# Main loop rescheduled so that each turn copies out and stores its own quad, with the v product opening the last accumulator of every quad

A Trainium2 kernel in raw Bass, reviewed for correctness before it was run.

## The reference

~~~python
import numpy as np
import jax
import jax.numpy as jnp
def _softmax(x, axis=-1):
    return jax.nn.softmax(x, axis=axis)
def _gelu(x):
    return jax.nn.gelu(x, approximate=True)
def _silu(x):
    return jax.nn.silu(x)
def _sigmoid(x):
    return jax.nn.sigmoid(x)
def _layernorm(x, axis=-1, eps=1e-05):
    m = jnp.mean(x, axis=axis, keepdims=True)
    v = jnp.var(x, axis=axis, keepdims=True)
    return (x - m) / jnp.sqrt(v + eps)
def _scatter_add(tgt, idx, src, axis=0):
    return tgt.at[idx].add(src)
def _segment_sum(src, seg, n):
    return jax.ops.segment_sum(src, seg, n)
kernel_name = 'mk_cond_resid_d4_seqx_r4_8ca259'
def setup_inputs(seed: int=0):
    np.random.seed(seed)
    _w = jnp.asarray
    def _rec_inputs():
        import jax
        import jax.numpy as jnp
        _rk = jax.random.key(seed)
        x = -0.000125 + 0.9999 * jax.random.normal(jax.random.fold_in(_rk, 1), (64, 64, 512), jnp.float32)
        _lenS = 64 - jax.random.randint(jax.random.fold_in(_rk, 7), (64,), 0, max(1, 64 // 4) + 1, jnp.int32)
        _lenS2 = 64 - jax.random.randint(jax.random.fold_in(_rk, 8), (64,), 0, max(1, 64 // 4) + 1, jnp.int32)
        itok_B_0_3 = jax.random.randint(jax.random.fold_in(_rk, 11), (64,), 0, 4, jnp.int32)
        itok_B_0_6 = jax.random.randint(jax.random.fold_in(_rk, 12), (64,), 0, 7, jnp.int32)
        itok_B_0_7 = jax.random.randint(jax.random.fold_in(_rk, 13), (64,), 0, 8, jnp.int32)
        itok_B_1_198 = jax.random.randint(jax.random.fold_in(_rk, 14), (64,), 1, 199, jnp.int32)
        return (x, itok_B_0_3, itok_B_0_6, itok_B_0_7, itok_B_1_198)
    x, itok_B_0_3, itok_B_0_6, itok_B_0_7, itok_B_1_198 = _rec_inputs()
    def _L0_cond_setup():
        import jax, jax.numpy as jnp
        import numpy as np
        B, S, D_IN, D_OUT, R, E = (8, 512, 512, 512, 16, 4)
        key = jax.random.key(seed)
        ks = jax.random.split(key, 7)
        x = jax.random.normal(ks[0], (B, S, D_IN), dtype=jnp.float32)
        W_base = jax.random.normal(ks[1], (D_OUT, D_IN), dtype=jnp.float32) * 0.02
        Wt = jax.random.normal(ks[2], (D_IN, D_IN), dtype=jnp.float32) * 0.02
        A = jax.random.normal(ks[3], (E, R, D_IN), dtype=jnp.float32) * 0.02
        B_w = jax.random.normal(ks[4], (E, D_OUT, R), dtype=jnp.float32) * 0.02
        Wp = jax.random.normal(ks[5], (D_OUT, D_OUT), dtype=jnp.float32) * 0.02
        scaling = jnp.ones((E,), dtype=jnp.float32)
        adapter_idx = jax.random.randint(ks[6], (B,), 0, E)
        return {'x': x, 'W_base': W_base, 'Wt': Wt, 'A': A, 'B_w': B_w, 'Wp': Wp, 'scaling': scaling, 'adapter_idx': adapter_idx}
    _L0_cond_all = _L0_cond_setup()
    _L0_cond_in = {k: v for k, v in _L0_cond_all.items() if k in ('W_base', 'Wt', 'A', 'B_w', 'Wp', 'scaling')}
    del _L0_cond_all
    def _L1_cond_setup():
        import jax, jax.numpy as jnp
        import numpy as np
        B, T, D_IN, D_OUT = (16, 512, 512, 512)
        N_ADAPTERS, RANK = (8, 16)
        key = jax.random.key(seed)
        k_x, k_w, k_a, k_b, k_s, k_idx = jax.random.split(key, 6)
        x = jax.random.normal(k_x, (B, T, D_IN), dtype=jnp.float32)
        W = jax.random.normal(k_w, (D_OUT, D_IN), dtype=jnp.float32) * (1.0 / np.sqrt(D_IN))
        A = jax.random.normal(k_a, (N_ADAPTERS, RANK, D_IN), dtype=jnp.float32) * 0.02
        Bm = jax.random.normal(k_b, (N_ADAPTERS, D_OUT, RANK), dtype=jnp.float32) * 0.02
        scalings = jnp.ones((N_ADAPTERS,), dtype=jnp.float32)
        adapter_idx = jax.random.randint(k_idx, (B,), 0, N_ADAPTERS, dtype=jnp.int32)
        return {'x': x, 'W': W, 'A': A, 'Bm': Bm, 'scalings': scalings, 'adapter_idx': adapter_idx}
    _L1_cond_all = _L1_cond_setup()
    _L1_cond_in = {k: v for k, v in _L1_cond_all.items() if k in ('W', 'A', 'Bm', 'scalings')}
    del _L1_cond_all
    def _L2_cond_setup():
        import jax, jax.numpy as jnp
        import numpy as np
        B, C, D, T, N_SUBJECTS = (128, 64, 64, 512, 8)
        key = jax.random.key(seed)
        kx, ks, kw = jax.random.split(key, 3)
        x = jax.random.normal(kx, (B, C, T), dtype=jnp.float32)
        subjects = jax.random.randint(ks, (B,), 0, N_SUBJECTS, dtype=jnp.int64)
        weights = jax.random.normal(kw, (N_SUBJECTS, C, D), dtype=jnp.float32) * (1.0 / C ** 0.5)
        return {'x': x, 'subjects': subjects, 'weights': weights}
    _L2_cond_all = _L2_cond_setup()
    _L2_cond_in = {k: v for k, v in _L2_cond_all.items() if k in ('weights',)}
    del _L2_cond_all
    def _L3_cond_setup():
        import jax, jax.numpy as jnp
        import numpy as np
        B, C, T = (128, 64, 512)
        S, D = (200, 64)
        key = jax.random.key(seed)
        k1, k2, k3 = jax.random.split(key, 3)
        x = jax.random.normal(k1, (B, C, T), dtype=jnp.float32)
        conditions = jax.random.randint(k2, (B,), 0, S, dtype=jnp.int64)
        weights = jax.random.normal(k3, (S, C, D), dtype=jnp.float32) / jnp.sqrt(jnp.float32(C))
        return {'x': x, 'conditions': conditions, 'weights': weights}
    _L3_cond_all = _L3_cond_setup()
    _L3_cond_in = {k: v for k, v in _L3_cond_all.items() if k in ('weights',)}
    del _L3_cond_all
    return {'x': x, 'itok_B_0_3': itok_B_0_3, 'itok_B_0_6': itok_B_0_6, 'itok_B_0_7': itok_B_0_7, 'itok_B_1_198': itok_B_1_198, 'L0_cond_W_base': _L0_cond_in['W_base'], 'L0_cond_Wt': _L0_cond_in['Wt'], 'L0_cond_A': _L0_cond_in['A'], 'L0_cond_B_w': _L0_cond_in['B_w'], 'L0_cond_Wp': _L0_cond_in['Wp'], 'L0_cond_scaling': _L0_cond_in['scaling'], 'L1_cond_W': _L1_cond_in['W'], 'L1_cond_A': _L1_cond_in['A'], 'L1_cond_Bm': _L1_cond_in['Bm'], 'L1_cond_scalings': _L1_cond_in['scalings'], 'L2_cond_weights': _L2_cond_in['weights'], 'L3_cond_weights': _L3_cond_in['weights']}
def reference(x, itok_B_0_3, itok_B_0_6, itok_B_0_7, itok_B_1_198, L0_cond_W_base, L0_cond_Wt, L0_cond_A, L0_cond_B_w, L0_cond_Wp, L0_cond_scaling, L1_cond_W, L1_cond_A, L1_cond_Bm, L1_cond_scalings, L2_cond_weights, L3_cond_weights):
    import jax
    import jax.numpy as jnp
    def _L0_cond_ref(x, W_base, Wt, A, B_w, Wp, scaling, adapter_idx):
        import jax, jax.numpy as jnp
        import numpy as np
        B, S, D_IN, D_OUT, R, E = (8, 512, 512, 512, 16, 4)
        base = jnp.einsum('bsi,oi->bso', x, W_base)
        h = jnp.einsum('bsi,ji->bsj', x, Wt)
        Ab = A[adapter_idx]
        Bb = B_w[adapter_idx]
        sc = scaling[adapter_idx]
        z = jnp.einsum('bsj,brj->bsr', h, Ab)
        l = jnp.einsum('bsr,bor->bso', z, Bb)
        lora_out = jnp.einsum('bso,po->bsp', l, Wp) * sc[:, None, None]
        return base + lora_out
    def _L1_cond_ref(x, W, A, Bm, scalings, adapter_idx):
        import jax, jax.numpy as jnp
        import numpy as np
        B, T, D_IN, D_OUT = (16, 512, 512, 512)
        N_ADAPTERS, RANK = (8, 16)
        H = jnp.einsum('btd,od->bto', x, W)
        A_b = A[adapter_idx]
        B_b = Bm[adapter_idx]
        s_b = scalings[adapter_idx]
        xa = jnp.einsum('btd,brd->btr', x, A_b)
        delta = jnp.einsum('btr,bor->bto', xa, B_b)
        delta = jax.lax.stop_gradient(delta * s_b[:, None, None])
        return H + delta
    def _L2_cond_ref(x, subjects, weights):
        import jax, jax.numpy as jnp
        import numpy as np
        B, C, D, T, N_SUBJECTS = (128, 64, 64, 512, 8)
        w = weights[subjects]
        out = jnp.einsum('bct,bcd->bdt', x, w)
        return out
    def _L3_cond_ref(x, conditions, weights):
        import jax, jax.numpy as jnp
        import numpy as np
        B, C, T = (128, 64, 512)
        S, D = (200, 64)
        w = weights[conditions]
        return jnp.einsum('bct,bcd->bdt', x, w)
    x = x + _L0_cond_ref(x, L0_cond_W_base, L0_cond_Wt, L0_cond_A, L0_cond_B_w, L0_cond_Wp, L0_cond_scaling, itok_B_0_3)
    x = x + _L1_cond_ref(x, L1_cond_W, L1_cond_A, L1_cond_Bm, L1_cond_scalings, itok_B_0_6)
    x = x + _L2_cond_ref(x, itok_B_0_7, L2_cond_weights)
    x = x + _L3_cond_ref(x, itok_B_1_198, L3_cond_weights)
    return x
_drawn_inputs = setup_inputs
def setup_inputs(seed=0):
    import zlib
    import numpy as np
    out = dict(_drawn_inputs(seed))
    spreads = {'L0_cond_scaling': (1.0, 0.6), 'L1_cond_scalings': (1.0, 0.6)}
    factors = {'L0_cond_Wt': 8.0,
     'L0_cond_A': 8.0,
     'L0_cond_B_w': 8.0,
     'L0_cond_Wp': 8.0,
     'L0_cond_W_base': 5.857}
    for name, (base, spread) in spreads.items():
        noise = np.random.default_rng([zlib.crc32(name.encode()), seed]).standard_normal(out[name].shape)
        drawn = base * np.exp(spread * noise) if base else spread * noise
        out[name] = jnp.asarray(drawn.astype(out[name].dtype))
    for name, factor in factors.items():
        out[name] = (out[name] * factor).astype(out[name].dtype)
    return out
~~~

## The kernel before

This version passed the check below.

Parts that the change does not touch are left out, as marked.

~~~python
from contextlib import ExitStack
import concourse.bass as bass
from concourse import mybir
ALU = mybir.AluOpType
ACT = mybir.ActivationFunctionType
F32 = mybir.dt.float32
F32R = mybir.dt.float32r
I32 = mybir.dt.int32
PART = 128
BATCH = 64
SEQ = 64
D = 512
RANK = 16
E0 = 4
E1 = 8
E2 = 8
E3 = 200
KC = D // PART
PAIRS = BATCH * SEQ // PART
QUAD = 4
QUADS = PAIRS // QUAD
R0 = E0 * RANK
R1 = E1 * RANK
EF = E0 * E1
ZR = 4 * RANK
def wait(eng, sem, value):
    if not isinstance(value, int) or value > 0:
        eng.wait_ge(sem, value)
def build(nc, x, e0_ids, e1_ids, e2_ids, e3_ids, w_base, w_t, a0, b0, w_p, s0, w1, a1, b1, s1, w2, w3, out):
    ctx = ExitStack()
    with ctx:
        def sb(name, shape, dt=F32, of=ctx):
            return of.enter_context(nc.sbuf_tensor(name, shape, dt))
        def sem(name):
            return ctx.enter_context(nc.semaphore(name))
        v_table = nc.dram_tensor("v_table", [R0 + R1, D], F32, kind="Internal").ap()
# ... lines 37 to 43 left out
        ef_code = sb("ef_code", [1, PAIRS], I32)
        g_code = sb("g_code", [1, QUADS], I32)
        lane = sb("lane", [PART, PAIRS], I32)
        lane64 = sb("lane64", [PART, PAIRS], I32)
# ... lines 48 to 51 left out
        ef_ids = sb("ef_ids", [PART, 3, BATCH])
        v_rows = sb("v_rows", [PART, 2, QUADS], I32)
        first = ExitStack()
        w1_sb = sb("w1_sb", [PART, KC, D], of=first)
        wp_sb = sb("wp_sb", [PART, KC, D], of=first)
        first.close()
        g01 = sb("g01", [PART, 2, KC, D], F32R)
        second = ExitStack()
        wb_sb = sb("wb_sb", [PART, KC, D], of=second)
        wt_sb = sb("wt_sb", [PART, KC, D], of=second)
        second.close()
        u_sel = [sb(f"u_sel{n}", [PART, KC, 2, ZR // 2]) for n in range(2)]
        v_sel = sb("v_sel", [PART, 2, D])
        o_sb = sb("o_sb", [PART, QUAD, D])
        y_all = [sb(f"y_all{n}", [PART, KC, PART]) for n in range(2)]
        third = ExitStack()
        wpT = sb("wpT", [PART, KC, D], of=third)
        third.close()
        yy = [sb(f"yy{u}", [PART, KC, 2, PART], F32R) for u in range(QUAD)]
        wb = sb("wb", [PART, 2, KC, D], F32R)
# ... lines 72 to 100 left out
        y_ps = ctx.enter_context(nc.psum_tensor("y_ps", [PART, 2, D], F32))
        o_ps = [ctx.enter_context(nc.psum_tensor(f"o_ps{n}", [PART, D], F32)) for n in range(QUAD)]
        z_ps = ctx.enter_context(nc.psum_tensor("z_ps", [PART, D], F32))
        p_ps = ctx.enter_context(nc.psum_tensor("p_ps", [PART, D], F32))
        bank = [y_ps[:, 0, :], p_ps[:, :], y_ps[:, 1, :], o_ps[2][:, :],
                o_ps[0][:, :], o_ps[1][:, :], z_ps[:, :], o_ps[3][:, :]]
        ones_set = sem("ones_set")
        ident_set = sem("ident_set")
# ... lines 109 to 134 left out
        v_done = sem("v_done")
        o_done, o_set, o_set_dve = sem("o_done"), sem("o_set"), sem("o_set_dve")
        o_out = [sem(f"o_out{h}") for h in range(2)]
        x_rows = x.rearrange("(n b) s d -> n (b s) d", b=2).rearrange("n p d -> p n d")
        out_rows = out.rearrange("(n b) s d -> n (b s) d", b=2).rearrange("n p d -> p n d")
        w3_flat = w3.rearrange("e c d -> (e c) d")
        ORDER = {"g1_0": 0, "g1_1": 1, "g1_2": 2, "g1_3": 6, "wpT_0": 0, "wpT_1": 1, "wpT_2": 2, "wpT_3": 6,
# ... lines 142 to 144 left out
        ACT_STEPS = ["g1_0", "wb_high_0", "g1_1", "wb_high_1", "g1_2", "g1_3", "wb_high_2", "wb_high_3",
# ... lines 146 to 148 left out
        DVE_STEPS = ["g1_0", "wb_low_0", "g1_1", "wb_low_1", "g1_2", "g1_3", "wb_low_2", "wb_low_3",
# ... lines 150 to 153 left out
        ACT_DONE = {name: n + 1 for n, name in enumerate(ACT_STEPS)}
        DVE_DONE = {name: n + 1 for n, name in enumerate(DVE_STEPS)}
# ... lines 156 to 167 left out
        def _(sp):
# ... lines 169 to 188 left out
            sp.dma_start(s1_sb[:, :], s1.partition_broadcast(PART)).then_inc(b1_in, 16)
            sp.dma_start(b1_sb[:, :, :, :], b1.rearrange("e (p s) r -> p e s r", s=KC)).then_inc(b1_in, 16)
            for n, t in enumerate((e0_ids, e1_ids, e2_ids)):
                rows = PART if n < 2 else 1
                sp.dma_start(ids[0:rows, n, :], t.partition_broadcast(rows)).then_inc(ids_in, 16)
            def load(i, h):
                wait(sp, y_done, QUAD * (i - 1) + 2 * h + 2)
                sp.dma_start(x_raw[:, 2 * h:2 * h + 2, :],
                             x_rows[:, bass.ds(QUAD * i + 2 * h, 2), :]).then_inc(x_in[h], 16)
            def store_last(u):
                if u == 1:
                    sp.wait_ge(o_set_dve, 2 * (QUADS - 1) + 1)
                else:
                    sp.wait_ge(o_set, 2 * (QUADS - 1) + (u + 1) // 2 + 1)
                sp.dma_start(out_rows[:, PAIRS - QUAD + u, :], o_sb[:, u, :]).then_inc(o_out[u // 2], 16)
            def store(i, h):
                sp.wait_ge(o_set, 2 * i + h + 1)
                sp.wait_ge(o_set_dve, 2 * i + h + 1)
                sp.dma_start(out_rows[:, bass.ds(QUAD * i + 2 * h, 2), :],
                             o_sb[:, 2 * h:2 * h + 2, :]).then_inc(o_out[h], 16)
            for h in range(2):
                load(0, h)
            sp.wait_ge(setup_act, ACT_DONE["v1"])
            sp.dma_start(v_table[R0:, :], v1[:, :]).then_inc(table_out, 16)
            sp.wait_ge(setup_act, ACT_DONE["v0g1"])
            sp.dma_start(v_table[0:R0, :], v0g1[:, :]).then_inc(table_out, 16)
            load(1, 0)
            load(1, 1)
            load(2, 0)
            def turn(i, loads=2):
                for h in range(2):
                    store(i - 1, h)
                    if loads > h:
                        load(i + 1 + h, 1 - h)
            with sp.Fori(1, QUADS - 2) as i:
                turn(i)
            turn(QUADS - 2, 1)
            turn(QUADS - 1, 0)
            for u in range(QUAD):
                store_last(u)
            for h in range(2):
                sp.wait_ge(o_out[h], 16 * (QUADS - 1) + 32)
        @block.gpsimd
        def _(pool):
            nc.gpsimd.memset(ident[:, :], 0.0).then_inc(ones_set, 1)
            nc.gpsimd.iota(lane[:, :], pattern=[[0, PAIRS]], base=0, channel_multiplier=1).then_inc(iota_set, 1)
            nc.gpsimd.memset(owner[:, :], 1.0).then_inc(ones_set, 1)
            pool.wait_ge(ones_set, 2)
            nc.gpsimd.affine_select(out=ident[:, :], in_=ident[:, :], compare_op=ALU.not_equal, fill=1.0,
                                    base=0, pattern=[[-1, PART]], channel_multiplier=1).then_inc(ident_set, 1)
            nc.gpsimd.affine_select(out=owner[:, :], in_=owner[:, :], compare_op=ALU.is_ge, fill=0.0,
                                    base=0, pattern=[[-RANK, E1]], channel_multiplier=1).then_inc(ones_set, 1)
            pool.wait_ge(ones_set, 3)
            nc.gpsimd.affine_select(out=owner[:, :], in_=owner[:, :], compare_op=ALU.is_ge, fill=0.0,
                                    base=RANK - 1, pattern=[[RANK, E1]], channel_multiplier=-1).then_inc(ident_set, 1)
            def gather_w3(pairs):
                for j in pairs:
                    pool.indirect_dma_start(
                        out=w3_all[:, j, :], out_offset=None, in_=w3_flat,
                        in_offset=bass.IndirectOffsetOnAxis(ap=w3_rows[:, j:j + 1], axis=0)
                    ).then_inc(w3_in[min(j // QUAD, 2)], 16)
            def fetch_v(i):
                wait(pool, v_done, 2 * QUAD * i)
                for h in range(2):
                    pool.indirect_dma_start(
# ... lines 254 to 287 left out
            fetch_v(0)
            for i in range(QUADS):
                for h in range(2):
                    to, part = next_half(i, h)
                    if to < QUADS:
                        if h == 0 and i > 0:
                            fetch_v(i)
                        pool.wait_ge(z_done, 2 * i + h + 1)
                        for u in range(2 * part, 2 * part + 2):
                            place_u(to, u)
                    if h == 0 and i < QUADS - 2:
                        pool.wait_ge(w3_plus, i + 2)
                        gather_w3(range(QUAD * (i + 2), QUAD * (i + 3)))
        @block.scalar
        def _(act):
# ... lines 303 to 324 left out
            read("v0T", v0T[:, 0, :, :, :], bank_of("v0T")[:, 0:KC * R0].rearrange("p (k r) -> p k r", k=KC)
                 .unsqueeze(2).to_broadcast([PART, KC, 2, R0]))
            read("v1", v1[:, :].rearrange("p (n s) -> p s n", s=KC),
                 bank_of("v1").rearrange("p (s n) -> p s n", s=KC))
            read("gu1T", gu1T[:, :], bank_of("gu1T"))
            act.wait_ge(setup_dve, DVE_DONE["cross"])
            high(cross[:, 0, :], cross_all[:, :, :, :].rearrange("p f e r -> p (f e r)"))
            read("v0g1", v0g1[:, :], bank_of("v0g1")[0:R0, :])
            read("gu1", gu1[:, :, :, :].rearrange("p k f r -> p (k f r)"), bank_of("gu1"))
            def high_y(i, u):
                act.wait_ge(yf_set, QUAD * i + u + 1)
                wait(act, o_done, QUAD * (i - 1) + u + 1)
                nc.scalar.activation(yy[u][:, :, 0, :], y_all[u % 2][:, :, :], ACT.Copy).then_inc(yh_set, 1)
            def copy_p(i):
                act.wait_ge(p_done, 2 * QUAD * (i + 1))
                wait(act, y_done, QUAD * i)
                nc.scalar.activation(p_now[:, :, :], p_ps[:, 0:QUAD * SEQ].rearrange("p (n d) -> p n d", d=SEQ),
                                     ACT.Copy).then_inc(p_set, 1)
            def copy_z(i, h):
                act.wait_ge(z_done, 2 * i + h + 1)
                wait(act, v_done, 2 * QUAD * i)
                nc.scalar.activation(z[:, h, :], z_ps[:, 0:SEQ], ACT.Copy).then_inc(z_set, 1)
            def copy_out(i, u):
                act.wait_ge(v_done, 2 * QUAD * (i + 1))
                wait(act, o_out[u // 2], 16 * i)
                nc.scalar.activation(o_sb[:, u, :], o_ps[u][:, :], ACT.Copy).then_inc(o_set, 1)
            def turn(i, first=False):
                if not first:
                    for u in (0, 2):
                        copy_out(i - 1, u)
                copy_z(i, 0)
                if not first:
                    copy_p(i + 1)
                for u in range(2, QUAD):
                    high_y(i, u)
                copy_z(i, 1)
                if first:
                    copy_p(1)
                for u in range(2):
                    high_y(i + 1, u)
            read("u0", u_tab[:, :, 0:E0, :].rearrange("p k e r -> p k (e r)"),
                 bank_of("u0")[:, 0:KC * R0].rearrange("p (k r) -> p k r", k=KC))
            copy_p(0)
            high_y(0, 0)
            for t in range(KC):
                read(f"g01_{t}", g01[:, 0, t, :], bank_of(f"g01_{t}"))
                if t == 0:
                    high_y(0, 1)
            turn(0, first=True)
            with act.Fori(1, QUADS - 1) as i:
                turn(i)
            for u in (0, 2):
                copy_out(QUADS - 2, u)
            copy_z(QUADS - 1, 0)
            for u in range(2, QUAD):
                high_y(QUADS - 1, u)
            copy_z(QUADS - 1, 1)
            for u in (0, 2):
                copy_out(QUADS - 1, u)
            act.wait_ge(o_done, PAIRS)
            act.wait_ge(o_out[1], 16 * (QUADS - 1))
            nc.scalar.activation(o_sb[:, QUAD - 1, :], o_ps[QUAD - 1][:, :], ACT.Copy).then_inc(o_set, 1)
        @block.vector
        def _(dve):
            def link(ins):
                steps[0] += 1
                ins.then_inc(code_step, 1)
                dve.wait_ge(code_step, steps[0])
            steps = [0]
            def find_w3_rows():
                dve.wait_ge(e3_in, 16)
                dve.wait_ge(iota_set, 1)
                for b in range(2):
                    half = slice(SEQ * b, SEQ * b + SEQ)
                    link(nc.vector.tensor_scalar(lane64[half, :], lane[half, :], float(-SEQ * b), None, ALU.add))
                    last = nc.vector.scalar_tensor_tensor(
                        out=w3_rows[half, :], in0=ids[half, 3, :].rearrange("p (j b) -> p b j", b=2)[:, b],
                        scalar=float(SEQ), in1=lane64[half, :], op0=ALU.mult, op1=ALU.add)
                    if b == 0:
                        link(last)
                last.then_inc(rows_set, 1)
            def find_row_shift():
                dve.wait_ge(iota_set, 1)
                even = owner[:, :].rearrange("p (j two) -> p two j", two=2)[:, 0]
                link(nc.vector.tensor_tensor(is_e2[:, :], even[:, 0:2], even[:, 2:4], ALU.add))
                link(nc.vector.tensor_tensor(is_e[:, :], is_e2[:, 0:1], is_e2[:, 1:2], ALU.add))
                for g in range(4):
                    rows = slice(2 * RANK * g, 2 * RANK * g + 2 * RANK)
                    link(nc.vector.scalar_tensor_tensor(
                        out=row_shift[rows, :], in0=is_e[rows, :], scalar=float(RANK - R0), in1=lane[rows, 0:1],
                        op0=ALU.mult, op1=ALU.add))
                    link(nc.vector.tensor_scalar(row_shift[rows, :], row_shift[rows, :],
                                                 float(R0 - RANK - 2 * RANK * g), None, ALU.add))
            def find_v_rows():
                link(nc.vector.tensor_tensor(ef_ids[:, 0, :], ids[:, 0, :], ids[:, 1, :], ALU.subtract))
                link(nc.vector.tensor_tensor(ef_ids[:, 1, :], ef_ids[:, 0, :],
                                             is_e[:, :].to_broadcast([PART, BATCH]), ALU.mult))
                link(nc.vector.tensor_tensor(ef_ids[:, 2, :], ef_ids[:, 1, :], ids[:, 1, :], ALU.add))
                for g in range(4):
                    rows = slice(2 * RANK * g, 2 * RANK * g + 2 * RANK)
                    step = 5 - 2 * (g % 2)
                    pick = ef_ids[rows, 2, :].rearrange("p (i c) -> p c i", i=QUADS)[:, g:g + step + 1:step]
                    nc.vector.scalar_tensor_tensor(
                        out=v_rows[rows, :, :], in0=pick, scalar=float(RANK),
                        in1=row_shift[rows, :].unsqueeze(2).to_broadcast([2 * RANK, 2, QUADS]),
                        op0=ALU.mult, op1=ALU.add).then_inc(v_rows_set, 1)
            def scale(n, b_in, b_sb, b_by, s_sb):
                dve.wait_ge(b_in, 32)
                nc.vector.tensor_tensor(b_by[:, :, :, :].rearrange("p s e r -> p e s r"), b_sb[:, :, :, :],
                                        s_sb[:, :].unsqueeze(2).unsqueeze(3).to_broadcast([PART, n, KC, RANK]),
                                        ALU.mult).then_inc(b_scaled, 1)
            def read(name, dst, src, in1, op):
                dve.wait_ge(setup_ps, place[name] + 1)
                nc.vector.tensor_tensor(dst, src, in1, op).then_inc(setup_dve, 1)
            def low(dst, src, high, ready):
                dve.wait_ge(setup_act, ACT_DONE[ready])
                nc.vector.tensor_tensor(dst, src, high.bitcast(F32), ALU.subtract).then_inc(setup_dve, 1)
            def read_low(name, dst, src, high):
                dve.wait_ge(setup_act, ACT_DONE[name])
                read(name, dst, src, high.bitcast(F32), ALU.subtract)
            def low_wb(k):
                low(wb[:, 1, k, :], wb_sb[:, k, :], wb[:, 0, k, :], f"wb_high_{k}")
            def low_g1(k):
                read_low(f"g1_{k}", g1[:, 1, k, :], bank_of(f"g1_{k}"), g1[:, 0, k, :])
            dve.wait_ge(ident_set, 2)
            for b in range(2):
                half = slice(SEQ * b, SEQ * b + SEQ)
                nc.vector.tensor_copy(ident2[half, :], ident[half, half]).then_inc(ident2_set, 1)
                nc.vector.tensor_copy(fold[half, :], ident[half, half]).then_inc(ident2_set, 1)
            nc.vector.tensor_tensor(owner0[:, :], owner[:, 0:E0], owner[:, E0:], ALU.add).then_inc(ident2_set, 1)
            find_row_shift()
            for k in range(2):
# ... lines 457 to 464 left out
            def copy(name, dst, src):
                dve.wait_ge(setup_ps, place[name] + 1)
                nc.vector.tensor_copy(dst, src).then_inc(setup_dve, 1)
            for s in range(1, KC, 2):
                copy(f"wpT_{s}", wpT[:, s, :], bank_of(f"wpT_{s}"))
# ... lines 470 to 478 left out
            read_low("v0T", v0T[:, 1, :, :, :], bank_of("v0T")[:, 0:KC * R0].rearrange("p (k r) -> p k r", k=KC)
                     .unsqueeze(2).to_broadcast([PART, KC, 2, R0]), v0T[:, 0, :, :, :])
            dve.wait_ge(ids_in, 48)
            link(nc.vector.scalar_tensor_tensor(out=code_part[:, 0, :], in0=ids[0:1, 1, :], scalar=float(E0),
                                                in1=ids[0:1, 0, :], op0=ALU.mult, op1=ALU.add))
            ef = code_part[:, 0, :].rearrange("p (j b) -> p b j", b=2)
            link(nc.vector.scalar_tensor_tensor(out=ef_code[:, :], in0=ef[:, 1], scalar=float(E0 * E1),
                                                in1=ef[:, 0], op0=ALU.mult, op1=ALU.add))
            src, step_of = ids[0:1, 2, :], float(E2)
            for to in (code_part[:, 1, 0:BATCH // 2], code_part[:, 2, 0:BATCH // 4], g_code[:, :]):
                two = src.rearrange("p (j b) -> p b j", b=2)
                last = nc.vector.scalar_tensor_tensor(out=to, in0=two[:, 1], scalar=step_of, in1=two[:, 0],
                                                      op0=ALU.mult, op1=ALU.add)
                src, step_of = to, step_of * step_of
                if to.shape[1] > QUADS:
                    link(last)
            last.then_inc(code_set, 1)
            find_v_rows()
            dve.wait_ge(ident2_set, 5)
            read("cross", cross_all[:, :, :, :],
                 bank_of("cross")[:, 0:R1].rearrange("p (f r) -> p f r", r=RANK)
# ... lines 500 to 502 left out
            def copy_y(i, u):
                dve.wait_ge(y_done, QUAD * i + u // 2 * 2 + 2)
                wait(dve, z_done, 2 * i + u // 2)
                wait(dve, yl_set, QUAD * i + u - 1)
                nc.vector.tensor_copy(y_all[u % 2][:, :, :].rearrange("p k (b t) -> p b k t", b=2),
                                      y_of(u)).then_inc(yf_set, 1)
            def low_y(i, u):
                dve.wait_ge(yh_set, QUAD * i + u + 1)
                wait(dve, o_done, QUAD * (i - 1) + u + 1)
                nc.vector.tensor_tensor(yy[u][:, :, 1, :], y_all[u % 2][:, :, :],
                                        yy[u][:, :, 0, :].bitcast(F32), ALU.subtract).then_inc(yl_set, 1)
            def add_w3(i):
                if isinstance(i, int) and i < 2:
                    dve.wait_ge(w3_in[i], 16 * QUAD)
                else:
                    dve.wait_ge(w3_in[2], 16 * QUAD * (i - 1))
                wait(dve, p_done, 2 * QUAD * i)
                nc.vector.tensor_tensor(w3_now[:, :, :], w3_all[:, bass.ds(QUAD * i, QUAD), :], ident2[:, :].unsqueeze(1).to_broadcast([PART, QUAD, SEQ]),
                                        ALU.add).then_inc(w3_plus, 1)
            def load_g(i):
                return dve.value_load(g_code[0:1, bass.ds(i, 1)], min_val=0, max_val=E2 ** (2 * QUAD) - 1)
            def place_w2(i):
                wait(dve, p_done, 2 * QUAD * i)
                code = load_g(i)
                for u in range(QUAD):
                    for b in range(2):
                        g = (code >> (3 * (2 * u + b))) & (E2 - 1)
                        rows = slice(SEQ * b, SEQ * b + SEQ)
                        nc.vector.tensor_copy(w2_sel[rows, u, :],
                                              w2T[rows, bass.ds(g, 1), :].rearrange("p a c -> p (a c)")
                                              ).then_inc(w2_placed, 1)
            def copy_out(i, u):
                dve.wait_ge(v_done, 2 * QUAD * (i + 1))
                wait(dve, o_out[u // 2], 16 * i)
                nc.vector.tensor_copy(o_sb[:, u, :], o_ps[u][:, :]).then_inc(o_set_dve, 1)
            def pass_y(i, h):
                for u in range(2 * h, 2 * h + 2):
                    copy_y(i, u)
                for u in range(2 * h, 2 * h + 2):
                    low_y(i, u)
            def turn(i, first=False, ahead=True, more=True):
                if not first:
                    for u in (1, 3):
                        copy_out(i - 1, u)
                pass_y(i, 1)
                if ahead:
                    place_w2(i + 2)
                if more:
                    pass_y(i + 1, 0)
                if ahead:
                    add_w3(i + 2)
            add_w3(0)
            dve.wait_ge(setup_dve, DVE_DONE["w2T"])
            dve.wait_ge(code_set, 1)
            place_w2(0)
            dve.wait_ge(setup_act, ACT_DONE["gu1"])
            for k in range(KC):
                read(f"up_{k}", u_tab[:, k, E0:, :].rearrange("p (f e) r -> p f e r", f=E1),
                     bank_of(f"up_{k}").rearrange("p (f e r) -> p f e r", f=E1, e=E0),
                     gu1[:, k, :, :].unsqueeze(2).to_broadcast([PART, E1, E0, RANK]), ALU.add)
            def low_g01(t):
                read_low(f"g01_{t}", g01[:, 1, t, :], bank_of(f"g01_{t}"), g01[:, 0, t, :])
            place_w2(1)
            add_w3(1)
            for u in range(2):
                copy_y(0, u)
            low_y(0, 0)
            low_g01(0)
            low_y(0, 1)
            for t in range(1, KC):
                low_g01(t)
            turn(0, first=True)
            with dve.Fori(1, QUADS - 2) as i:
                turn(i)
            turn(QUADS - 2, ahead=False)
            turn(QUADS - 1, ahead=False, more=False)
            copy_out(QUADS - 1, 1)
        @block.tensor
        def _(pe):
            def free_bank(name):
                last = None
                for before in list(ORDER)[:place[name]]:
                    if ORDER[before] == ORDER[name]:
                        last = before
                if last in ACT_DONE:
                    pe.wait_ge(setup_act, ACT_DONE[last])
                if last in DVE_DONE:
                    pe.wait_ge(setup_dve, DVE_DONE[last])
            def mm(dst, lhsT, rhs, start, stop):
                return nc.tensor.matmul(dst, lhsT, rhs, start=start, stop=stop)
            def product(dst, lhsT, rhs, chunks=KC):
                for k in range(chunks):
                    for a, b in ((0, 0), (0, 1), (1, 0)):
                        last = mm(dst, lhsT(a, k), rhs(b, k), k == 0 and a == b == 0, k == chunks - 1 and a == 1)
                return last
            def flip(name, src, chunks, rows=PART):
                for k in range(chunks):
                    last = nc.tensor.transpose(bank_of(name)[:, rows * k:rows * k + rows],
                                               src[:, PART * k:PART * k + PART], ident[0:rows, 0:rows])
                last.then_inc(setup_ps, 1)
            def g01_part(k, t, parts):
                for a, b in parts:
                    last = mm(bank_of(f"g01_{t}"), wb[:, a, k, PART * t:PART * t + PART], g1[:, b, k, :],
                              k == 0 and a == b == 0, k == KC - 1 and a == 1)
                return last
            def g01_step(k):
# ... lines 609 to 613 left out
                for t in range(KC):
                    last = g01_part(k, t, ((0, 1), (1, 0)) if k == 0 else ((0, 0), (0, 1), (1, 0)))
                    if k == KC - 1:
                        last.then_inc(setup_ps, 1)
            def keep_warm(count):
                for _ in range(count):
                    nc.tensor.transpose(o_ps[3][:, 0:PART], ident[:, :], ident[:, :])
            pe.wait_ge(ident_set, 1)
            keep_warm(16)
# ... lines 623 to 671 left out
            pe.wait_ge(setup_dve, DVE_DONE["a1T"])
            product(bank_of("gu1T"), lambda a, k: a1T[:, a, k, :], lambda b, k: wb[:, b, k, :]).then_inc(setup_ps, 1)
            free_bank("cross")
            pe.wait_ge(setup_dve, DVE_DONE["v0T"])
            product(bank_of("cross")[:, 0:R1], lambda a, k: v0T[:, a, k, :, :].rearrange("p t r -> p (t r)"),
                    lambda b, k: a1T[:, b, k, :]).then_inc(setup_ps, 1)
            free_bank("v0g1")
            pe.wait_ge(setup_dve, DVE_DONE["g1_3"])
            product(bank_of("v0g1")[0:R0, :], lambda a, k: v0T[:, a, k, 0, :],
                    lambda b, k: g1[:, b, k, :]).then_inc(setup_ps, 1)
            def token_ready(i):
                pe.wait_ge(w2_placed, 2 * QUAD * (i + 1))
                pe.wait_ge(w3_plus, i + 1)
                wait(pe, p_set, i)
            def token_mix(i):
                for u in range(QUAD):
                    for b in range(2):
                        rows = slice(SEQ * b, SEQ * b + SEQ)
                        mm(p_ps[rows, SEQ * u:SEQ * u + SEQ], w2_sel[rows, u, :], w3_now[rows, u, :],
                           True, True).then_inc(p_done, 1)
            def mix_ready(i, h):
                pe.wait_ge(x_in[h], 16 * (i + 1))
                pe.wait_ge(p_set, i + 1)
            def mix(h):
                for u in range(2 * h, 2 * h + 2):
                    for k in range(KC):
                        for half in range(2):
                            to = slice(SEQ * half, SEQ * half + SEQ)
                            col = D // 2 * (u % 2) + SEQ * k
                            d = PART * k + SEQ * half
                            for b in range(2):
                                rows = slice(SEQ * b, SEQ * b + SEQ)
                                last = mm(y_ps[to, b, col:col + SEQ], x_raw[rows, u, d:d + SEQ], p_now[rows, u, :],
                                          True, True)
                    last.then_inc(y_done, 1)
            def bank_free(i, u):
                wait(pe, o_set if u % 2 == 0 else o_set_dve, 2 * (i - 1) + u // 2 + 1)
            def apply(i, u, ready=None, first=False, behind_v=False):
                if not behind_v:
                    bank_free(i, u)
                pe.wait_ge(yl_set, QUAD * i + u + 1)
                for k in range(KC):
                    if first:
                        pe.wait_ge(setup_dve, DVE_DONE[f"g01_{k}"])
                    mm(o_ps[u][:, :], yy[u][:, k, 0, :], g01[:, 0, k, :], k == 0 and not behind_v, False)
                    mm(o_ps[u][:, :], yy[u][:, k, 0, :], g01[:, 1, k, :], False, False)
                    if k == KC - 1 and ready is not None:
                        ready()
                    last = mm(o_ps[u][:, :], yy[u][:, k, 1, :], g01[:, 0, k, :], False, behind_v and k == KC - 1)
                last.then_inc(o_done, 1)
            def close_ready(i, h):
                pe.wait_ge(z_set, 2 * i + h + 1)
                pe.wait_ge(v_in, 16 * 2 * (i + 1))
            def close(last=False):
                for u in range(QUAD):
                    opens = last and u == QUAD - 1
                    for b in range(2):
                        rows, to = z_rows(u, b), slice(SEQ * b, SEQ * b + SEQ)
                        mm(o_ps[u][to, :], z[rows, u // 2, :], v_sel[rows, u // 2, :],
                           opens, not opens).then_inc(v_done, 1)
            def reduce_ready(i, h):
                pe.wait_ge(yf_set, QUAD * i + 2 * h + 2)
                pe.wait_ge(u_placed, 4 * (QUAD * i + 2 * h + 2))
                wait(pe, z_set, 2 * i + h)
            def reduce(h):
                for k in range(KC):
                    for u in range(2 * h, 2 * h + 2):
                        for b in range(2):
                            done = mm(z_ps[z_rows(u, b), 0:SEQ], u_sel[u % 2][:, k, b, :],
                                      y_all[u % 2][:, k, SEQ * b:SEQ * b + SEQ], k == 0, k == KC - 1)
                done.then_inc(z_done, 1)
            def turn(i, first=False, last=False):
                reduce_ready(i, 0)
                if not first and not last:
                    token_ready(i + 1)
                reduce(0)
                if not first and not last:
                    token_mix(i + 1)
                apply(i, 0, lambda: mix_ready(i, 1), first)
                mix(1)
                apply(i, 1)
                reduce_ready(i, 1)
                if first:
                    token_ready(1)
                reduce(1)
                if first:
                    token_mix(1)
                if last:
                    def v_ready():
                        bank_free(i, QUAD - 1)
                        close_ready(i, 1)
                    apply(i, 2, v_ready)
                    close(last=True)
                    apply(i, 3, behind_v=True)
                else:
                    apply(i, 2, lambda: mix_ready(i + 1, 0))
                    mix(0)
                    apply(i, 3, lambda: close_ready(i, 1))
                    close()
            free_bank("gu1")
            pe.wait_ge(setup_act, ACT_DONE["gu1T"])
            flip("gu1", gu1T, KC)
            free_bank("u0")
            pe.wait_ge(setup_dve, DVE_DONE["u0T"])
            pe.wait_ge(ident2_set, 5)
            for k in range(KC):
                last = mm(bank_of("u0")[:, R0 * k:R0 * k + R0], u0T[:, PART * k:PART * k + PART], fold[:, :], True, True)
            last.then_inc(setup_ps, 1)
            pe.wait_ge(setup_dve, DVE_DONE["cross_low"])
            for k in range(KC):
                free_bank(f"up_{k}")
                for b in range(2):
                    last = mm(bank_of(f"up_{k}"), u0T[:, PART * k:PART * k + PART], cross[:, b, :], b == 0, b == 1)
                last.then_inc(setup_ps, 1)
            pe.wait_ge(setup_dve, DVE_DONE["up_0"])
            token_ready(0)
            token_mix(0)
            g01_step(2)
            pe.wait_ge(setup_dve, DVE_DONE["up_3"])
            mix_ready(0, 0)
            mix(0)
            g01_step(3)
            turn(0, first=True)
            with pe.Fori(1, QUADS - 1) as i:
                turn(i)
            turn(QUADS - 1, last=True)
_INS = ['x', 'itok_B_0_3', 'itok_B_0_6', 'itok_B_0_7', 'itok_B_1_198',
        'L0_cond_W_base', 'L0_cond_Wt', 'L0_cond_A', 'L0_cond_B_w', 'L0_cond_Wp', 'L0_cond_scaling',
        'L1_cond_W', 'L1_cond_A', 'L1_cond_Bm', 'L1_cond_scalings', 'L2_cond_weights', 'L3_cond_weights']
def kernel(**inputs):
# ... lines 802 to 804 left out
    from concourse.bass_utils import run_bass_kernel_spmd as _run
    nc = _bacc.Bacc("TRN2", target_bir_lowering=False, num_devices=1)
    arrays, args = {}, []
    for name in _INS:
        a = _np.ascontiguousarray(inputs[name])
        arrays[f"in_{name}_dram"] = a
        args.append(nc.dram_tensor(f"in_{name}_dram", a.shape, _mybir.dt.from_np(a.dtype), kind="ExternalInput").ap())
    args.append(nc.dram_tensor("out_dram", (BATCH, SEQ, D), F32, kind="ExternalOutput").ap())
# ... lines 813 to 816 left out
~~~

## The change

Every quad now follows the schedule that only the last quad used. The tensor engine runs `close()` before the fourth `apply`, so banks 0 to 2 of `o_ps` finish early and bank 3 is opened by the v product and completed by `apply(i, 3, behind_v=True)`. The scalar and vector engines copy the results of quad `i` out inside turn `i` instead of turn `i + 1`. The sync engine stores quad `i` in the same turn, between the prefetches of the coming x halves, so the special prologue and tail code goes away.

~~~diff
--- before.py
+++ after.py
@@ -211,20 +211,17 @@
             sp.wait_ge(setup_act, ACT_DONE["v1"])
             sp.dma_start(v_table[R0:, :], v1[:, :]).then_inc(table_out, 16)
             sp.wait_ge(setup_act, ACT_DONE["v0g1"])
             sp.dma_start(v_table[0:R0, :], v0g1[:, :]).then_inc(table_out, 16)
-            load(1, 0)
-            load(1, 1)
-            load(2, 0)
             def turn(i, loads=2):
                 for h in range(2):
-                    store(i - 1, h)
                     if loads > h:
                         load(i + 1 + h, 1 - h)
+                    store(i, h)
+            turn(0)
             with sp.Fori(1, QUADS - 2) as i:
                 turn(i)
             turn(QUADS - 2, 1)
-            turn(QUADS - 1, 0)
             for u in range(QUAD):
                 store_last(u)
             for h in range(2):
                 sp.wait_ge(o_out[h], 16 * (QUADS - 1) + 32)
@@ -347,22 +344,22 @@
             def copy_out(i, u):
                 act.wait_ge(v_done, 2 * QUAD * (i + 1))
                 wait(act, o_out[u // 2], 16 * i)
                 nc.scalar.activation(o_sb[:, u, :], o_ps[u][:, :], ACT.Copy).then_inc(o_set, 1)
-            def turn(i, first=False):
-                if not first:
-                    for u in (0, 2):
-                        copy_out(i - 1, u)
+            def turn(i, last=False, first=False):
                 copy_z(i, 0)
-                if not first:
+                if not first and not last:
                     copy_p(i + 1)
                 for u in range(2, QUAD):
                     high_y(i, u)
                 copy_z(i, 1)
                 if first:
                     copy_p(1)
-                for u in range(2):
-                    high_y(i + 1, u)
+                for u in (0, 2):
+                    copy_out(i, u)
+                if not last:
+                    for u in range(2):
+                        high_y(i + 1, u)
             read("u0", u_tab[:, :, 0:E0, :].rearrange("p k e r -> p k (e r)"),
                  bank_of("u0")[:, 0:KC * R0].rearrange("p (k r) -> p k r", k=KC))
             copy_p(0)
             high_y(0, 0)
@@ -372,16 +369,9 @@
                     high_y(0, 1)
             turn(0, first=True)
             with act.Fori(1, QUADS - 1) as i:
                 turn(i)
-            for u in (0, 2):
-                copy_out(QUADS - 2, u)
-            copy_z(QUADS - 1, 0)
-            for u in range(2, QUAD):
-                high_y(QUADS - 1, u)
-            copy_z(QUADS - 1, 1)
-            for u in (0, 2):
-                copy_out(QUADS - 1, u)
+            turn(QUADS - 1, last=True)
             act.wait_ge(o_done, PAIRS)
             act.wait_ge(o_out[1], 16 * (QUADS - 1))
             nc.scalar.activation(o_sb[:, QUAD - 1, :], o_ps[QUAD - 1][:, :], ACT.Copy).then_inc(o_set, 1)
         @block.vector
@@ -539,17 +529,20 @@
                 for u in range(2 * h, 2 * h + 2):
                     copy_y(i, u)
                 for u in range(2 * h, 2 * h + 2):
                     low_y(i, u)
-            def turn(i, first=False, ahead=True, more=True):
-                if not first:
-                    for u in (1, 3):
-                        copy_out(i - 1, u)
+            def copy_last(i):
+                dve.wait_ge(o_done, QUAD * (i + 1))
+                wait(dve, o_out[1], 16 * i)
+                nc.vector.tensor_copy(o_sb[:, QUAD - 1, :], o_ps[QUAD - 1][:, :]).then_inc(o_set_dve, 1)
+            def turn(i, ahead=True, more=True):
                 pass_y(i, 1)
                 if ahead:
                     place_w2(i + 2)
+                copy_out(i, 1)
                 if more:
                     pass_y(i + 1, 0)
+                    copy_last(i)
                 if ahead:
                     add_w3(i + 2)
             add_w3(0)
             dve.wait_ge(setup_dve, DVE_DONE["w2T"])
@@ -570,14 +563,13 @@
             low_g01(0)
             low_y(0, 1)
             for t in range(1, KC):
                 low_g01(t)
-            turn(0, first=True)
+            turn(0)
             with dve.Fori(1, QUADS - 2) as i:
                 turn(i)
             turn(QUADS - 2, ahead=False)
             turn(QUADS - 1, ahead=False, more=False)
-            copy_out(QUADS - 1, 1)
         @block.tensor
         def _(pe):
             def free_bank(name):
                 last = None
@@ -721,11 +713,11 @@
                 last.then_inc(o_done, 1)
             def close_ready(i, h):
                 pe.wait_ge(z_set, 2 * i + h + 1)
                 pe.wait_ge(v_in, 16 * 2 * (i + 1))
-            def close(last=False):
+            def close():
                 for u in range(QUAD):
-                    opens = last and u == QUAD - 1
+                    opens = u == QUAD - 1
                     for b in range(2):
                         rows, to = z_rows(u, b), slice(SEQ * b, SEQ * b + SEQ)
                         mm(o_ps[u][to, :], z[rows, u // 2, :], v_sel[rows, u // 2, :],
                            opens, not opens).then_inc(v_done, 1)
@@ -755,20 +747,18 @@
                     token_ready(1)
                 reduce(1)
                 if first:
                     token_mix(1)
-                if last:
-                    def v_ready():
-                        bank_free(i, QUAD - 1)
-                        close_ready(i, 1)
-                    apply(i, 2, v_ready)
-                    close(last=True)
-                    apply(i, 3, behind_v=True)
-                else:
-                    apply(i, 2, lambda: mix_ready(i + 1, 0))
+                def v_ready():
+                    bank_free(i, QUAD - 1)
+                    close_ready(i, 1)
+                    if not last:
+                        mix_ready(i + 1, 0)
+                apply(i, 2, v_ready)
+                close()
+                if not last:
                     mix(0)
-                    apply(i, 3, lambda: close_ready(i, 1))
-                    close()
+                apply(i, 3, behind_v=True)
             free_bank("gu1")
             pe.wait_ge(setup_act, ACT_DONE["gu1T"])
             flip("gu1", gu1T, KC)
             free_bank("u0")
~~~

## The check

The check is the build for the chip, then a run in the instruction-level simulator with its race detector on. The run must end, and the outputs must be finite and agree with the reference within bounds. The ways it can end:

A. it passes
B. a data race: two accesses to the same memory (SBUF, PSUM or DRAM) that nothing orders, a PSUM bank conflict among them
C. a semaphore race: a wait that different increments can meet, or an increment or clear that is not ordered with a wait and can change what the wait sees
D. deadlock or hang: instructions wait on each other for ever, whether the build finds the cycle, the simulator stops, or the run times out
E. NaN or inf turns up in an output or on the way
F. wrong values: finite, but they differ from the reference by more than the check allows
G. a read of memory that was never written or still holds another tile's data, or an access out of bounds
H. the build refuses the kernel: no space, an operand or instruction that the hardware rules do not allow, or a check of the builder such as low-precision accumulation
I. the chip stops the program with an error

## The review, before the run

QUADS is 8, QUAD is 4, and every quad loads two x halves.

**x loads (least trusted place).** `turn(i)` on the sync engine calls `load(i + 1 + h, 1 - h)`, which is `load(i+1, 1)` and then `load(i+2, 0)`.
- The old code issued `load(1, 0)`, `load(1, 1)` and `load(2, 0)` by hand before starting at `turn(1)`.
- The new code deletes all three and adds `turn(0)`, which issues only `load(1, 1)` and `load(2, 0)`.
- The loop over 1..5 issues (2..6, 1) and (3..7, 0), and `turn(6, 1)` issues (7, 1).
- Half 1 is therefore loaded for quads 0..7, but half 0 only for 0 and 2..7. Nothing issues `load(1, 0)`. The omitted sync lines come before `load` is defined and are unchanged.

**Effect in trip 0.**
- The tensor engine reaches `apply(0, 2, v_ready)`. Both `bank_free` thresholds are 0 and skipped. `close_ready(0, 1)` needs `z_set` 2 and `v_in` 32, which arrive.
- Then `mix_ready(1, 0)` waits for `x_in[0]` at 32. Only `load(0, 0)` has run, so it stands at 16.
- The sync engine passes `load(1, 1)` (`y_done` at 4) and enters `store(0, 0)`, waiting for `o_set` at 1. `load(2, 0)`, the next increment of `x_in[0]`, stands behind that store.
- `o_set` comes from the scalar engine's `copy_out(0, 0)`, which waits for `v_done` at 8.
- `v_done` comes from `close()`, which the tensor engine issues only after `v_ready`.
- The cycle is tensor → `x_in[0]` → sync → `o_set` → scalar → `v_done` → tensor. The vector engine stops in `copy_out(0, 1)` on the same `v_done`.
- Putting `load(2, 0)` ahead of the store would not break the cycle. It waits for `y_done` at 6, which the blocked `mix(0)` of quad 1 must supply. It would also bring the wrong quad's data.

**Checked and found sound otherwise.**
- Bank 3 accumulation: `close()` opens it with start on partitions 0–63 and 64–127. These are separate quadrants, so neither start clears the other's written bits, as the PSUM page of the Trainium skill describes. `apply(..., behind_v=True)` never starts and ends with stop.
- Bank 3 reuse: `bank_free(i, 3)` wants `o_set_dve` at 2i, which `copy_last(i-1)` supplies. `copy_last` waits for `o_done` at 4(i+1), so `apply(i, 3)` has finished.
- Banks 0–2: the copies wait for `v_done` at 8(i+1), and the next `apply` waits for the matching copy.
- `o_sb` reuse: every copy waits for `o_out[u // 2]` at 16i. That counts the stores of quads 0..i-1.
- `y_ps` reuse: `mix(0)` follows `apply(i, 2)`, which needs `yl_set` at 4i+3. The vector engine has by then run both `copy_y` calls of that half.
- `z` reuse: `copy_z(i+1, …)` waits for `v_done` at 8(i+1).
- `p_now`: `copy_p` still waits for `y_done`, and `mix_ready` waits for `p_set`.
- Vector order: `place_w2(i+2)` needs `p_done` at 8(i+2). `token_mix(i+1)` gives that earlier in the same tensor turn.
- Tail counts: `store_last` waits for `o_set` 15, 16 and 17 and `o_set_dve` 15, and all are reached. `o_out[h]` would end at 7·16 + 32 = 144, as waited for.
- Build: signatures and call sites agree, and no shape, dtype or allocation changes.
- Numerics: only the summation order in bank 3 changes.

No new unordered access occurs before the stall. Trip 0 up to `v_ready` has the old orderings, and the early `load(1, 1)` still waits for `mix(1)`.

Chances: A 1%, B 1%, C 1%, D 94%, E 0.5%, F 1%, G 0.5%, H 0.5%, I 0.5%.

Forecast: D

## The result

The version deadlocked.

~~~text
DeadlockException: Deadlock detected!
simulate(): machine quiescent with 8 timeline(s) still parked — deadlock:
  core 0 I-2070: parked on SemWait { wait: SyncWait { sync_type: semaphore, id: 150, ant_name: Some("v_done"), wait_mode: sem_ge_imm, wait_value: Some(8), wait_reg: None }, receive_overhead_ns: 8 }
  core 0 I-2072: parked on DeviceAcquire { device: Engine { engine: Activation, component: WAIT_STAGE }, role: OTHER, parts: DeviceParts { mask: 65535, mode: 0 } }
  core 0 I-2074: parked on DeviceAcquire { device: Engine { engine: Activation, component: WAIT_STAGE }, role: OTHER, parts: DeviceParts { mask: 65535, mode: 0 } }
  core 0 I-2642: parked on SemWait { wait: SyncWait { sync_type: semaphore, id: 150, ant_name: Some("v_done"), wait_mode: sem_ge_imm, wait_value: Some(8), wait_reg: None }, receive_overhead_ns: 7 }
  core 0 I-2645: parked on DeviceAcquire { device: Engine { engine: DVE, component: WAIT_STAGE }, role: OTHER, parts: DeviceParts { mask: 65535, mode: 0 } }
  core 0 I-3326: parked on SemWait { wait: SyncWait { sync_type: semaphore, id: 140, ant_name: Some("x_in0"), wait_mode: sem_ge_imm, wait_value: Some(32), wait_reg: None }, receive_overhead_ns: 12 }
  core 0 I-551: parked on SemWait { wait: SyncWait { sync_type: semaphore, id: 150, ant_name: Some("v_done"), wait_mode: sem_ge_imm, wait_value: Some(8), wait_reg: None }, receive_overhead_ns: 8 }
  core 0 I-83: parked on SemWait { wait: SyncWait { sync_type: semaphore, id: 152, ant_name: Some("o_set"), wait_mode: sem_ge_imm, wait_value: Some(1), wait_reg: None }, receive_overhead_ns: 0 }
  Core 0: PE waits for SP, SP waits for ACT, ACT waits for PE.
  The program has branches, so an instruction said to be still to come may never run.
  Core 0: PE is stuck at I-3326 (EventSemaphore, just before kernel.py:584): x_in0 (Sem140) is 16 and must be >= 32. SP I-86 (DMACopy, kernel.py:196) would add 16, but comes 2 instructions after I-83, where SP is stuck; 1 more instruction would add to it.
  Core 0: SP is stuck at I-83 (EventSemaphore, just before kernel.py:207): o_set (Sem152) is 0 and must be >= 1. ACT I-2070 (Activation, kernel.py:347) would add 1, but ACT is stuck at it; 6 more instructions would add to it.
  Core 0: ACT is stuck at I-2070 (Activation, kernel.py:347): v_done (Sem150) is 0 and must be >= 8. PE I-3328 (Matmult, kernel.py:584) would add 1, but comes 2 instructions after I-3326, where PE is stuck; 23 more instructions would add to it.
[cut]
~~~

## The repair

A later version passed the same check. Against the failing version:

~~~diff
--- before.py
+++ after.py
@@ -206,18 +206,19 @@
                 sp.wait_ge(o_set_dve, 2 * i + h + 1)
                 sp.dma_start(out_rows[:, bass.ds(QUAD * i + 2 * h, 2), :],
                              o_sb[:, 2 * h:2 * h + 2, :]).then_inc(o_out[h], 16)
             for h in range(2):
                 load(0, h)
             sp.wait_ge(setup_act, ACT_DONE["v1"])
             sp.dma_start(v_table[R0:, :], v1[:, :]).then_inc(table_out, 16)
             sp.wait_ge(setup_act, ACT_DONE["v0g1"])
             sp.dma_start(v_table[0:R0, :], v0g1[:, :]).then_inc(table_out, 16)
+            load(1, 0)
             def turn(i, loads=2):
                 for h in range(2):
                     if loads > h:
                         load(i + 1 + h, 1 - h)
                     store(i, h)
             turn(0)
             with sp.Fori(1, QUADS - 2) as i:
                 turn(i)
             turn(QUADS - 2, 1)
~~~

## Why

The fault is on the sync engine (SP). The change deleted `load(1, 0)`, `load(1, 1)` and `load(2, 0)` and put `turn(0)` in their place. With `load(i + 1 + h, 1 - h)`, `turn(0)` issues `load(1, 1)` and `load(2, 0)`. No line issues `load(1, 0)` any more.

`x_in[0]` is therefore 16, from `load(0, 0)`, until `load(2, 0)` runs.

Code order in the first trip:

- **PE.** `apply(0, 2, v_ready)` calls `mix_ready(1, 0)`, which waits for `x_in[0]` at 16·2 = 32. After it come the last matmul of that `apply`, then `close()`, whose matmuls add to `v_done`, then `mix(0)`.
- **SP.** `load(1, 1)`, then `store(0, 0)` with `sp.wait_ge(o_set, 2 * i + h + 1)`, value 1, then `load(2, 0)`.
- **ACT.** `copy_out(0, 0)` waits for `v_done` at 8 and is the first instruction to add to `o_set`.

PE waits for a load behind SP's store. SP's store waits for ACT's copy. ACT's copy waits for `close()`, which stands behind PE's wait. The tool prints "PE waits for SP, SP waits for ACT, ACT waits for PE", with `x_in0` 16 against 32, `o_set` 0 against 1 and `v_done` 0 against 8.

The remaining increments place this in turn 0:

- For `v_done`, I-3328 and "23 more" make 24. That is 8 matmuls each in `turn(0)`, the loop body and `turn(QUADS - 1, last=True)`, so none had run.
- For `o_set`, I-2070 and "6 more" make 7. That is two copies in each of the same three places and one at the end.
- For `x_in[0]`, I-86 and "1 more" make 2: `load(2, 0)` and the load in the loop body.

SP I-86 is thus `load(2, 0)`. Running it earlier would not help. It waits for `y_done` at 6, and only 4 exist until quad 1's `mix(0)`, which needs the missing load.

The total is short as well. One load, one in `turn(0)` and five in the loop give 7·16 = 112, while `mix_ready(7, 0)` needs 128.

The repair adds one line, `load(1, 0)`, before SP's `turn`. It waits for `y_done` at 2, which quad 0's `mix(0)` gives before `turn(0)` on PE. SP then issues this load before it meets `store(0, 0)`, so `x_in[0]` can reach 32 without that store.

Later trips follow. `load(i + 2, 0)` in turn i waits for quad i+1's `mix(0)` and feeds `mix_ready(i + 2, 0)` one turn later. The total becomes 128. This is a cure: the missing data is fetched, no wait is weakened, and the later version passed with outputs compared.

Nothing else in the reschedule differs between the two versions. The new `close()` order, `copy_last` and the ACT and DVE turns were not at fault here.

The part of the tool message printed here does not name the engine of I-551 and I-2642, both parked on `v_done` at 8. Pool's `fetch_v(1)` and DVE's `copy_out(0, 1)` have that wait, but either way they only hang behind the same cycle.

## On a chip

Yes: the three engines wait on semaphores that no instruction still able to run will raise, so the kernel would hang on a chip as well. This rests on the code and on the Trainium skill's page "Debugging Trainium Hangs", which lists an unsatisfiable set of semaphore waits as a cause of kernel hangs; it was not run on a chip.

## The review in hindsight

The review was right in the letter, the cause and the cycle. The deciding step was to expand `load(i + 1 + h, 1 - h)` for each call of `turn` and list the pairs: "Half 1 is therefore loaded for quads 0..7, but half 0 only for 0 and 2..7. Nothing issues `load(1, 0)`."

It then put numbers to the waits in trip 0, `x_in[0]` at 16 against 32, and followed the block through `o_set` and `v_done` back to the tensor engine. The tool reported the same three waits. It also tested the tempting reordering of `load(2, 0)` and ruled it out through `y_done` at 6.

Its list of sound places is borne out by the repair, which changes none of them and passes. No real flaw stands out.

## What to carry to other kernels

When hand-written prefetches are folded into a loop body or an extra call of it, write out every (quad, half) pair that the prologue, each trip and the tail now issue, and compare the list with what the consumer waits for. An index that shifts with an inner variable, such as `i + 1 + h` with `1 - h`, may start the two halves at different quads, so one half still needs a load of its own in the prologue. Then check that the load a consumer needs does not stand, on its issuing engine, behind a store that waits, directly or through other engines, for work that comes after that consumer's wait.
